# A change to a kernel

A Trainium2 kernel in raw Bass. Each change is traced through the code before it is run; then its result is given, and at the end why.

## The inputs

From the reference program:

~~~python
kernel_name = 'mk_decoder_preln_d2_seqx_r4_f2d535'
~~~

The reference program's inputs, by name, type and shape:

~~~text
x: float32 [8, 256, 256]
ctx_1024: float32 [8, 256, 256]
mask_SxS2_ik0: int32 [256, 256]
L0_attn_W_Q: float32 [256, 1024]
L0_attn_b_Q: float32 [1024]
L0_attn_W_K: float32 [256, 256]
L0_attn_b_K: float32 [256]
L0_attn_W_V: float32 [256, 256]
L0_attn_b_V: float32 [256]
L0_attn_sink_scalars: float32 [64]
L0_attn_v_nulls: float32 [4, 256]
L0_attn_W_O: float32 [4, 256, 256]
L0_attn_W_O_bias: float32 [4, 256]
L0_xattn_Wq: float32 [256, 256]
L0_xattn_bq: float32 [256]
L0_xattn_Wk: float32 [256, 256]
L0_xattn_bk: float32 [256]
L0_xattn_Wv: float32 [256, 256]
L0_xattn_bv: float32 [256]
L0_xattn_scale: float32 [1, 1, 256]
L0_ffn_Wq: float32 [16, 64, 256]
L0_ffn_Wk: float32 [16, 64, 256]
L0_ffn_Wv: float32 [8, 64, 256]
L0_ffn_Ws: float32 [16, 8, 256]
L0_ffn_Wd: float32 [16, 8, 256]
L0_ffn_Wo: float32 [8, 256, 64]
L1_attn_context: float32 [2, 512, 192]
L1_attn_Wq: float32 [256, 1024]
L1_attn_Wk: float32 [192, 1024]
L1_attn_Wv: float32 [192, 1024]
L1_attn_Wout: float32 [1024, 256]
L1_attn_bout: float32 [256]
L1_xattn_w_q: float32 [256, 1024]
L1_xattn_w_k: float32 [256, 1024]
L1_xattn_w_v: float32 [256, 1024]
L1_xattn_out_w: float32 [256, 1024]
L1_xattn_out_b: float32 [256]
L1_ffn_w_in: float32 [1024, 256]
L1_ffn_w_out: float32 [256, 512]
L1_ffn_w1: float32 [1024, 256]
L1_ffn_w2: float32 [8, 256, 512]
L1_ffn_wg: float32 [2, 256]
L1_ffn_we: float32 [8, 256]
L1_ffn_gb: float32 [2]
L1_ffn_eb: float32 [8]
~~~

## The kernel

This version passes the check below. Parts that the changes do not touch are left out, as marked.

~~~python
from contextlib import ExitStack
import itertools
import math
import numpy as np
import concourse.bass as bass
from concourse import mybir
F32 = mybir.dt.float32
I32 = mybir.dt.int32
F32R = mybir.dt.float32r
ALU = mybir.AluOpType
ACT = mybir.ActivationFunctionType
AX = mybir.AxisListType
P = 128
B, T, D = 8, 256, 256
TILES = B * T // P
TT = T // P
CC = D // P
LN_EPS = 1e-5
class Scope:
# ... lines 20 to 23 left out
    def sb(self, name, shape, dtype=F32):
        return self.stack.enter_context(self.nc.sbuf_tensor(f"{self.prefix}_{name}", shape, dtype))
    def sem(self, name):
        handle = Scope.semaphores.enter_context(self.nc.semaphore(f"{self.prefix}_{name}"))
        Scope.of_stage.append(handle)
        return handle
    def sems(self, name, n):
        return [self.sem(f"{name}{i}") for i in range(n)]
class Steps:
    def __init__(self, eng, sem, base=0, per=None):
        self.eng, self.sem, self.base, self.per, self.n = eng, sem, base, per, 0
# ... lines 35 to 37 left out
    def wait(self):
        self.eng.wait_ge(self.sem, self.base + self.n)
# ... lines 40 to 44 left out
def alone(eng, sem, value, passed):
    eng.wait_ge(sem, value)
    eng.sem_inc(passed, 1)
def chunked(w):
    return w.rearrange("(k p) n -> p k n", p=P)
def over_partitions(v, n):
    return v.rearrange("(a n) -> a n", a=1).to_broadcast([P, n])
HERE, AHEAD, OLD = "new", "ahead", "old"
def wait(eng, sem, value):
    if not isinstance(value, int) or value > 0:
        eng.wait_ge(sem, value)
def wait_alone(eng, sem, value, passed):
    if not isinstance(value, int) or value > 0:
        alone(eng, sem, value, passed)
# ... lines 59 to 69 left out
def split_product(pe, out, lhsT, rhs, start, stop):
    pe.matmul(out, lhsT[0], rhs[0], start=start, stop=False)
    pe.matmul(out, lhsT[0], rhs[1], start=False, stop=False)
    return pe.matmul(out, lhsT[1], rhs[0], start=False, stop=stop)
# ... lines 74 to 83 left out
        before = [run * len(range(r, TILES, LN_RING)) for r in range(LN_RING)]
# ... lines 85 to 95 left out
        block = stack.enter_context(nc.Block())
        @block.sync
        def _(sp):
            for dst, src in loads:
                sp.dma_start(dst, src).then_inc(loaded, 16)
        @block.vector
        def _(dve):
            step = Steps(dve, norm.own, run * (TILES + 3))
            step.did(dve.memset(eps[:], LN_EPS))
            for t in range(TILES):
                step.did(dve.bn_stats(stats[:, t, :], x_all[:, t, :]))
            step.wait()
            for t in range(TILES):
                ins = dve.bn_aggr(mean_var[:, t, :], stats[:, t, :])
            ins.then_inc(variance_ready, 1)
            dve.wait_ge(std_ready, run + 1)
            step.link(dve.reciprocal(rstd[:], std[:]))
            step.link(dve.scalar_tensor_tensor(shift[:], mean_var[:, :, 0], -1.0, rstd[:], ALU.mult, ALU.mult))
            for t in range(TILES):
                r, again = t % LN_RING, t // LN_RING
                wait(dve, transposed[r], before[r] + again)
                dve.tensor_scalar(xn[:, r, :], x_all[:, t, :], rstd[:, t:t + 1], shift[:, t:t + 1],
                                  ALU.mult, ALU.add).then_inc(normalised[r], 1)
        @block.tensor
        def _(pe):
            for t in range(TILES):
                r, again = t % LN_RING, t // LN_RING
                pe.wait_ge(normalised[r], before[r] + again + 1)
                wait(pe, copied[r], before[r] + again)
                for c in range(CC):
                    ins = pe.transpose(psT[:, r, c, :], xn[:, r, c * P:(c + 1) * P], ident[:])
                ins.then_inc(transposed[r], 1)
        @block.scalar
        def _(act):
            act.wait_ge(variance_ready, run + 1)
            act.activation(std[:], mean_var[:, :, 1], ACT.Sqrt, bias=eps[:, 0:1]).then_inc(std_ready, 1)
            for t in range(TILES):
                r, again = t % LN_RING, t // LN_RING
                act.wait_ge(transposed[r], before[r] + again + 1)
                act.activation(xnT_all[:, t // TT, :, t % TT * P:(t % TT + 1) * P], psT[:, r],
                               ACT.Copy).then_inc(copied[r], 1)
BR, NH, DH = 4, 16, 16
PAIRS_OF_HEADS, QUADS, SLOTS = NH // 2, NH // 4, 3
PAIR_RING = 4
COLS = T + P
# ... lines 141 to 168 left out
def attention0(nc, norm, x_all, xnT_all, ident, psum, a):
    with ExitStack() as stack:
        s = Scope(nc, stack, "a0")
        wq, wqs = s.sb("wq", [P, CC, BR * D]), s.sb("wqs", [P, CC, BR * D])
        wk, wks, wv = s.sb("wk", [P, CC, D]), s.sb("wks", [P, CC, D]), s.sb("wv", [P, CC, D])
        wo = s.sb("wo", [P, BR * CC, D])
# ... lines 175 to 184 left out
        bo = s.sb("bo", [P, BR, D])
# ... lines 186 to 196 left out
        ctx = s.sb("ctx", [P, BR * TT, NH, DH + 1])
        total = s.sb("total", [P, BR * TT, NH])
        ctxn = s.sb("ctxn", [P, TT, BR * NH, DH])
        ctxT = s.sb("ctxT", [P, TT, 8, P])
        psS = [psum[:, 2 * x:2 * x + 2, :].rearrange("p k n -> p (k n)") for x in range(SLOTS)]
        loaded, v_x_here = s.sem("loaded"), s.sem("v_x_here")
# ... lines 203 to 215 left out
        consts, passed, own = s.sem("consts"), s.sem("passed"), s.sem("own_setup")
        loads = [(wk[:], chunked(a["wk"])), (wks[:], chunked(a["wks"])), (wv[:], chunked(a["wv"])),
# ... lines 218 to 224 left out
        block = stack.enter_context(nc.Block())
        @block.sync
        def _(sp):
            with sp.Fori(0, B) as b:
                sp.wait_ge(v_done, b)
                sp.dma_start(xnT[:], xnT_all[:, bass.ds(b, 1), :, :]).then_inc(v_x_here, 16)
        @block.tensor
        def _(pe):
            pe.wait_ge(loaded, 16 * len(loads))
            def score_slot(bb, step, x):
# ... lines 235 to 241 left out
                rows = [slice(32 * (u % 8 // 2), 32 * (u % 8 // 2) + 32) for u in heads]
# ... lines 243 to 258 left out
            def sum_half(b, quad, half, bank):
# ... lines 260 to 266 left out
                for tile in range(TT):
                    for h4 in range(4):
                        branches = w[:, (2 * k + h4 % 2) % PAIR_RING, h4 // 2, 2 * half:2 * half + 2, :]
                        out = psum[VCOLS * h4:VCOLS * h4 + VCOLS, bank, :].rearrange("p (r t) -> p r t", r=2)
                        cols, to = (slice(0, T), out) if tile == 0 else (slice(T, COLS), out[:, :, P:T])
# ... lines 272 to 401 left out
        def _(pool):
# ... lines 403 to 408 left out
            def body(b, new, ahead, old):
                exists = {HERE: new, AHEAD: ahead, OLD: old}
                per_batch = PAIRS_OF_HEADS * SLOTS
                for step, x in itertools.product(range(PAIRS_OF_HEADS), range(EVEN_POINTS)):
# ... lines 413 to 460 left out
                    if old and (step, x) == (5, 0):
                        x_b = x_all[:, bass.ds((b - 1) * TT, TT), :]
                        pool.tensor_tensor(x_b, x_b, bo[:, 0:1, :].to_broadcast([P, TT, D]), ALU.add).then_inc(x_biased, 1)
            over_batches(pool, body)
        @block.vector
        def _(dve):
            dve.wait_ge(loaded, 16 * len(loads))
# ... lines 468 to 479 left out
            dve.tensor_scalar(bo[:, 0, :], bo[:, 0, :], 1.0 / BR, None, ALU.mult).then_inc(consts, 1)
# ... lines 481 to 531 left out
            def threshold(quad, head):
# ... lines 533 to 535 left out
                for r in range(BR):
                    part = w[:, (2 * k + pair) % PAIR_RING, h, r, :]
# ... lines 538 to 575 left out
def linear_attention(nc, norm, x_all, xnT_all, ident, psum, a):
    with ExitStack() as stack:
        s = Scope(nc, stack, "x0")
        wq, wk, wv = (s.sb(n, [P, CC, D]) for n in ("wq", "wk", "wv"))
# ... lines 580 to 584 left out
        xnT, ctxT = s.sb("xnT", [P, CC, T]), s.sb("ctxT", [P, CC, T])
# ... lines 586 to 593 left out
        loaded, x_here, ctx_here = s.sem("loaded"), s.sem("x_here"), s.sem("ctx_here")
        consts, own_setup, own_act, passed = s.sem("consts"), s.sem("own_setup"), s.sem("own_act"), s.sem("passed")
# ... lines 596 to 601 left out
        loads = [(wq[:], chunked(a["wq"])), (wk[:], chunked(a["wk"])), (wv[:], chunked(a["wv"])),
# ... lines 603 to 606 left out
        block = stack.enter_context(nc.Block())
        @block.sync
        def _(sp):
            with sp.Fori(0, B) as b:
                sp.wait_ge(projected, b * 3)
                sp.dma_start(xnT[:], xnT_all[:, bass.ds(b, 1), :, :]).then_inc(x_here, 16)
                sp.dma_start(ctxT[:], a["ctxT"][bass.ds(b * D, D), :].rearrange("(k p) n -> p k n", p=P))\
                  .then_inc(ctx_here, 16)
        @block.tensor
        def _(pe):
            pe.wait_ge(loaded, 16 * len(loads))
# ... lines 618 to 658 left out
        def _(act):
            act.wait_ge(consts, 1)
            step = Steps(act, own_act)
            act.preload_act_table_set("natural_log_exp_and_others")
            step.link(act.activation(scale_e[:], scale_e[:], ACT.Exp))
            step.link(act.activation(scale_e[:], scale_e[:], ACT.Ln, bias=1.0))
            act.preload_act_table_set("sqrt_and_others")
            def body(b, new, ahead, old):
                if new:
                    act.wait_ge(squared, b + 1)
                    act.wait_ge(cubed, b + 1)
                    for i in range(2 * TT):
                        ins = act.activation(f2[:, i, :], f3[:, i, :], ACT.Square, accum_out=norm6[:, i:i + 1])
                    ins.then_inc(sixth, 1)
                    act.wait_ge(ratio_ready, b + 1)
                    act.activation(factor[:], factor[:], ACT.Sqrt).then_inc(factor_ready, 1)
                    act.wait_ge(factor_ready, b + 1)
                    for i, done in ((TT, None), (TT + 1, k_scaled), (0, None), (1, q_scaled)):
                        ins = act.activation(f3[:, i, :], f3[:, i, :], ACT.Copy, scale=factor[:, i:i + 1])
                        if done:
                            ins.then_inc(done, 1)
                if ahead:
                    act.wait_ge(features_raw, b + 2)
                    for i in range(2 * TT):
                        ins = act.activation(f2[:, i, :], f[:, i, :], ACT.Square, accum_out=norm2[:, i:i + 1])
                    ins.then_inc(squared, 1)
            over_batches(act, body)
        @block.gpsimd
        def _(pool):
            def body(b, new, ahead, old):
                if old:
                    alone(pool, o_made, b, passed)
                    x_b = x_all[:, bass.ds((b - 1) * TT, TT), :]
                    pool.tensor_tensor(x_b, x_b, o[:], ALU.add).then_inc(x_added, 1)
            over_batches(pool, body)
        @block.vector
        def _(dve):
            dve.wait_ge(loaded, 16 * len(loads))
# ... lines 697 to 766 left out
def top2(dve, step, v, mask, work, red, rev, groups):
    wide = lambda r: r.unsqueeze(2).to_broadcast([P, groups, 8])
    eq, rest = work
    for rank in range(2):
        src = v if rank == 0 else rest
# ... lines 772 to 782 left out
SH, SDH, SE = 16, 64, 8
SG = SH * SE
# ... lines 785 to 788 left out
KO = SE * SDH // P
# ... lines 790 to 811 left out
def top2_rank(dve, step, rank, v, mask, work, red, rev, groups):
    wide = lambda r: r.unsqueeze(2).to_broadcast([P, groups, 8])
    eq, rest = work
    src = v if rank == 0 else rest
# ... lines 816 to 825 left out
def switch_attention(nc, norm, x_all, xnT_all, ident, psum, a, ended):
    with ExitStack() as stack:
        s = Scope(nc, stack, "f0")
        wg, wv = s.sb("wg", [P, CC, 2 * SG]), s.sb("wv", [P, CC, SE * SDH])
        wq, wk = s.sb("wq", [P, CC, SH * SDH]), s.sb("wk", [P, CC, SH * SDH])
        wo = s.sb("wo", [P, KO, D])
# ... lines 832 to 834 left out
        loaded = s.sem("loaded")
        loads = [(wg[:], chunked(a["wg"])), (wv[:], chunked(a["wv"])), (rev[:], over_partitions(a["rev"], 8)),
# ... lines 837 to 860 left out
        stored, blocks_here, picks_here, blank = (s.sem(n) for n in ("stored", "blocks_here", "picks_here", "blank"))
# ... lines 862 to 869 left out
        block = stack.enter_context(nc.Block())
# ... lines 871 to 874 left out
        def _(sp):
            sp.dma_start(xnT[:], xnT_all[:, 0]).then_inc(x_here, 16)
            def body(b, more):
                rows = bass.ds(b * T, T)
                sp.wait_ge(chosen, b + 1)
                wait(sp, mixed, b * MIXES)
                sp.dma_start(mix_rows[rows].rearrange("(t p) e h -> p t (e h)", p=P), mix[:].rearrange("p t e h -> p t (e h)"))\
                  .then_inc(stored, 16)
                sp.dma_start(pick_rows[rows].rearrange("(t p) m j e -> p t (m j e)", p=P), pick[:]).then_inc(stored, 16)
                sp.wait_ge(pv_taken, b * TT + TT)
                if more:
                    sp.dma_start(xnT[:], xnT_all[:, bass.ds(b + 1, 1), :, :]).then_inc(x_here, 16)
                sp.dma_start(pv_rows[rows].rearrange("(t p) e d -> p t (e d)", p=P), pv[:]).then_inc(stored, 16)
                sp.wait_ge(stored, b * 48 + 48)
                sp.wait_ge(blank, 2)
                sp.dma_start(pv_groups[:], pv_rows[rows].rearrange("(g k) e d -> (k e) g d", k=GROUP)).then_inc(blocks_here, 16)
                for k in range(GROUP):
                    sp.dma_start(mix_blocks[k * SE:(k + 1) * SE, :, k, :],
                                 mix_rows[rows].rearrange("(g k) e h -> k e g h", k=GROUP)[k]).then_inc(blocks_here, 16)
                wait(sp, u_ready, b * TT)
                for k in range(GROUP):
                    sp.dma_start(pick_blocks[k * SPAIRS:(k + 1) * SPAIRS, :, k, :, :].rearrange("p g j e -> p g (j e)"),
                                 pick_rows[rows].rearrange("(g k) m j e -> k m g (j e)", k=GROUP)[k]).then_inc(picks_here, 16)
            body(0, True)
            with sp.Fori(0, B - 2) as i:
                body(i + 1, True)
            body(B - 1, False)
        @block.gpsimd
        def _(pool):
            for sem in ended:
                pool.sem_clear(sem)
            pool.memset(mix_blocks[:], 0.0).then_inc(blank, 1)
            pool.memset(pick_blocks[:], 0.0).then_inc(blank, 1)
            def body(b, new, ahead, old):
                scaling = list(units(b, 1, new, old, SPAIRS))
                for p in range(SPAIRS):
                    if scaling[p]:
                        k, n = scaling[p]
                        alone(pool, inverted, n + 1, pool_passed)
                        for h in range(2):
                            for t in range(TT):
                                w = weights[:, k % WRING, h, t, :]
                                ins = pool.tensor_scalar(w, w, sums[:, k, h, t:t + 1], None, ALU.mult)
                        ins.then_inc(scaled, 1)
            over_batches(pool, body)
        @block.tensor
        def _(pe):
            pe.wait_ge(loaded, 16 * len(loads))
# ... lines 923 to 990 left out
            def body(b, new, ahead, old):
# ... lines 992 to 999 left out
                for p in range(SPAIRS):
                    n = b * SPAIRS + p
                    if new:
# ... lines 1003 to 1005 left out
                        for t in range(TT):
                            for h in range(2):
                                rows = slice(SDH * h, SDH * h + SDH)
                                ins = pe.matmul(psum[:, S0 + h, t * T:(t + 1) * T], qT[rows, p, t * P:(t + 1) * P],
                                                kT[rows, p, :], start=True, stop=True)
# ... lines 1011 to 1041 left out
        def _(act):
            def body(b, new, ahead, old):
                exists = {HERE: new, AHEAD: ahead, OLD: old}
                turning = list(units(b, 2, new, old, SPAIRS))
                for p in range(SPAIRS):
                    n = b * SPAIRS + p
                    def take(kind, i, when, bank):
                        bb = b + batch_of[when]
                        if kind == "qk":
                            act.wait_ge(qk_ready, bb * QK_ITEMS + i + 1)
                            m = i // 2
                            act.activation((qT, kT)[i % 2][:, 2 * m:2 * m + 2, :],
                                           psum[:, bank, :].rearrange("p (j t) -> p j t", j=2),
                                           ACT.Copy, scale=(SDH ** -0.5 if i % 2 == 0 else 1.0)).then_inc(qk_taken, 1)
                        elif kind == "pv":
                            act.wait_ge(pv_ready, bb * TT + i + 1)
                            wait(act, stored, bb * 48)
                            act.activation(pv[:, i, :], psum[:, bank, :], ACT.Copy).then_inc(pv_taken, 1)
# ... lines 1060 to 1075 left out
                    if turning[p]:
# ... lines 1077 to 1079 left out
                        act.activation(turned_w[:, k % 2].rearrange("p h j t -> p h (j t)"), psum[:, T0:T0 + 2, :],
                                       ACT.Copy).then_inc(turned_taken, 1)
# ... lines 1082 to 1086 left out
        def _(dve):
            dve.wait_ge(loaded, 16 * len(loads))
            STEPS = TOP2_STEPS + 2
            def body(b, new, ahead, old):
# ... lines 1091 to 1093 left out
                def take(kind, i, when, bank):
# ... lines 1095 to 1100 left out
                    elif kind == "mix":
                        dve.wait_ge(mixed, bb * MIXES + i + 1)
                        tokens = slice(2 * i * GROUP, 2 * i * GROUP + 2 * GROUP)
# ... lines 1104 to 1158 left out
AH, AD = 8, 128
KEYS, CTX = 1024, 192
KB = KEYS // P
SHARPEN = 1.5
A1_PAIRS = AH * B
QUARTER = KEYS // 4
STAT_RING = 8
# ... lines 1166 to 1181 stand in the diff
        q_made, q_high, q_low = s.sem("q_made"), s.sem("q_high"), s.sem("q_low")
# ... lines 1183 to 1198 stand in the diff
            def project_kv(n):
                h, i = n // B, n % B
                if n >= B:
                    wait(pe, out_taken, n - B - 1)
                    wait(pe, kv_low, n)
                elif n >= 4:
# ... lines 1205 to 1215 stand in the diff
                                            wv[0:rows, c, h * AD:(h + 1) * AD], start=(c == 0), stop=(c == 1))
                ins.then_inc(kv_made, 1)
            def project_q(n):
                h, b = n // B, n % B
                if n >= B:
                    pe.wait_ge(kv_low, B)
                    pe.wait_ge(q_low, n)
# ... lines 1223 to 1231 stand in the diff
                h, b = n // B, n % B
                pe.wait_ge(q_low, n + 1)
                if b == 0:
                    pe.wait_ge(kv_low, (h + 1) * B)
                if u < 2:
# ... lines 1237 to 1239 left out
                for half in range(2):
                    cols = slice(half * 512, (half + 1) * 512)
                    ins = split_product(pe, psum[:, 2 * t + half, :], [z[:, h % 2, b, t * P:(t + 1) * P] for z in qT],
                                        [z[:, h % 2, cols] for z in kT], True, True)
# ... lines 1244 to 1252 left out
            def values(n):
                h = n // B
                pe.wait_ge(low_taken, 4 * n + 4)
                pe.wait_ge(q_low, min(n + 2 + B, A1_PAIRS))
                wait(pe, oT_ready, n)
                for j in range(KB):
                    ins = split_product(pe, psum[:, 6, 0:T], [z[:, h % 2, j, :] for z in v],
                                        [z[:, n % 2, j, :] for z in turned_w], j == 0, j == KB - 1)
# ... lines 1261 to 1271 stand in the diff
                project_q(n)
            for n in range(A1_PAIRS + 2):
                here = n < A1_PAIRS
                if here:
                    scores(2 * n)
                if 1 <= n <= A1_PAIRS:
# ... lines 1278 to 1280 left out
                if n + B < A1_PAIRS:
                    project_q(n + B)
                if here:
                    scores(2 * n + 1)
                    turn(2 * n)
                if 1 <= n <= A1_PAIRS:
                    values(n - 1)
                if n + B < A1_PAIRS:
# ... lines 1289 to 1294 stand in the diff
                    act.wait_ge(scored if n % B == 0 else summed, (n // B - 1) * B * (2 if n % B == 0 else 1))
                to = kT[0][:, n // B % 2, n % B * QUARTER:(n % B + 1) * QUARTER] if n % B < 4 else \
                    v[0][:, n // B % 2, 2 * (n % B - 4):2 * (n % B - 4) + 2, :].rearrange("p j d -> p (j d)")
                act.activation(to, kv_bank(n), ACT.Copy).then_inc(kv_high, 1)
            def q_hi(n):
                act.wait_ge(q_made, n + 1)
                wait(act, scored, 2 * (n - 2 * B + 1))
                act.activation(qT[0][:, n // B % 2, n % B, :], q_bank(n), ACT.Copy, scale=SHARPEN * AD ** -0.5).then_inc(q_high, 1)
            def high(u, half):
                act.wait_ge(turned, 2 * u + half + 1)
                wait(act, summed, u // TT - 1)
                act.activation(turned_w[0][:, u // TT % 2, 4 * half:4 * half + 4, u % TT * P:(u % TT + 1) * P],
                               psum[:, 4 + half, :].rearrange("p (j t) -> p j t", t=P), ACT.Copy).then_inc(high_taken, 1)
            def exps(u):
                act.wait_ge(max_ready, u + 1)
                wait(act, turned, 2 * (u - 1))
                wait(act, inverted, u - STAT_RING + 1)
                act.activation(weights[u % 2][:], psum[:, 2 * (u % 2):2 * (u % 2) + 2, :].rearrange("p a n -> p (a n)"),
                               ACT.Exp, bias=negmax[:, u % STAT_RING:u % STAT_RING + 1],
                               accum_out=sums[:, u % STAT_RING:u % STAT_RING + 1]).then_inc(exp_done, 1)
# ... lines 1315 to 1322 stand in the diff
                here = n < A1_PAIRS
                if n >= 1:
                    for half in range(2):
                        high(2 * n - 1, half)
                if here:
                    exps(2 * n)
                if n + B < A1_PAIRS:
# ... lines 1330 to 1333 left out
                    exps(2 * n + 1)
                if n >= 1:
                    take_oT(n - 1)
                if n + B < A1_PAIRS:
                    kv_hi(n + B)
# ... lines 1339 to 1349 stand in the diff
                          [z[:, n // B % 2, 2 * (n % B - 4):2 * (n % B - 4) + 2, :].rearrange("p j d -> p (j d)") for z in v])
                dve.tensor_tensor(lo, kv_bank(n), hi.bitcast(F32), ALU.subtract).then_inc(kv_low, 1)
            def q_lo(n):
                dve.wait_ge(q_high, n + 1)
                hi, lo = (z[:, n // B % 2, n % B, :] for z in qT)
                dve.scalar_tensor_tensor(lo, q_bank(n), SHARPEN * AD ** -0.5, hi.bitcast(F32), ALU.mult, ALU.subtract)\
# ... lines 1356 to 1361 left out
            def low(u, half):
                dve.wait_ge(high_taken, 2 * u + half + 1)
                hi, lo = (z[:, u // TT % 2, 4 * half:4 * half + 4, u % TT * P:(u % TT + 1) * P] for z in turned_w)
                dve.tensor_tensor(lo, psum[:, 4 + half, :].rearrange("p (j t) -> p j t", t=P), hi.bitcast(F32), ALU.subtract)\
# ... lines 1366 to 1370 left out
            def add_out(n):
                b = n % B
                dve.wait_ge(out_made, n + 1)
                dve.wait_ge(inverted, 2 * n + 2)
                if n < B:
                    dve.wait_ge(x_biased, b + 1)
                for t in range(TT):
                    x_t = x_all[:, b * TT + t, :]
# ... lines 1379 to 1385 stand in the diff
                here = n < A1_PAIRS
                if here:
                    row_max(2 * n)
                if 1 <= n <= A1_PAIRS:
                    for half in range(2):
# ... lines 1391 to 1393 left out
                    add_out(n - 2)
                if n + B < A1_PAIRS:
                    q_lo(n + B)
                if here:
                    row_max(2 * n + 1)
# ... lines 1399 to 1404 stand in the diff
PAIRS = CH // 2
MASKED = -1e9
PAIR_BESIDE = {0: [("qk", 6, HERE), ("v", 0, HERE)], 1: [("qk", 7, HERE), ("v", 1, HERE)],
               2: [("qk", 0, AHEAD), ("qk", 1, AHEAD)], 3: [("out", 0, OLD), ("out", 1, OLD)],
               4: [("v", 2, HERE), ("v", 3, HERE)], 5: [("qk", 2, AHEAD)],
# ... lines 1410 to 1413 left out
def cross_attention1(nc, norm, x_all, xnT_all, ident, psum, a):
    with ExitStack() as stack:
        s = Scope(nc, stack, "x1")
        HD = CH * CD
# ... lines 1418 to 1420 left out
        halves = lambda name, shape: [s.sb(f"{name}_{part}", [P] + shape, F32R) for part in ("hi", "lo")]
        wq, wk, wv = (halves(n, [CC, HD]) for n in ("wq", "wk", "wv"))
        wo, bo = halves("wo", [HD // P, D]), s.sb("bo", [P, D])
        mask = s.sb("mask", [P, TT, T])
        xT, ctxT, ctx_raw = halves("xT", [CC, T]), halves("ctxT", [2, CC, T]), s.sb("ctx_raw", [P, CC, T])
        qT, kT = ([s.sb(f"{n}_{part}", [P, PAIRS, T], F32R) for part in ("hi", "lo")] for n in ("qT", "kT"))
# ... lines 1427 to 1432 left out
        oT = halves("oT", [PAIRS, T])
        loaded, ctx_here, own_setup, passed = (s.sem(n) for n in ("loaded", "ctx_here", "own_setup", "passed"))
        qk_ready, qk_high, qk_taken, v_ready, v_taken = (
            s.sem(n) for n in ("qk_ready", "qk_high", "qk_taken", "v_ready", "v_taken"))
        scored, maxed, max_ready, exp_done, inverted, scaled, turned, turned_taken, summed, oT_ready = (
            s.sem(n) for n in ("scored", "maxed", "max_ready", "exp_done", "inverted", "scaled", "turned",
                               "turned_taken", "summed", "oT_ready"))
        w_high, w_low, x_high, x_low, ctx_high, ctx_low, oT_high = (
            s.sem(n) for n in ("w_high", "w_low", "x_high", "x_low", "ctx_high", "ctx_low", "oT_high"))
# ... lines 1442 to 1445 left out
        loads = [(raw[0], chunked(a["wq"])), (raw[1], chunked(a["wk"])), (raw[2], chunked(a["wv"])), (raw[3], chunked(a["wo"])),
                 (bo[:], over_partitions(a["bo"], D)), (mask_i, chunked(a["mask"]))]
        normalise(nc, norm, x_all, xnT_all, ident, psum, loads, loaded)
        block = stack.enter_context(nc.Block())
# ... lines 1450 to 1456 left out
        def _(sp):
            for b in range(B):
                if b >= 1:
                    sp.wait_ge(ctx_low, b)
                sp.dma_start(ctx_raw[:], a["ctxT"][b * D:(b + 1) * D, :].rearrange("(k p) n -> p k n", p=P))\
                  .then_inc(ctx_here, 16)
        @block.tensor
        def _(pe):
            def beside_pair(b, kind, i, when, new, ahead, old):
                bb = b + batch_of[when]
                if kind == "qk":
# ... lines 1468 to 1472 left out
                    if i % 2:
                        pe.wait_ge(w_low, 2)
                        pe.wait_ge(ctx_low, bb + 1)
                    else:
                        pe.wait_ge(w_low, 1)
                        pe.wait_ge(x_low, bb + 1)
                    for j in range(2):
                        lo = (i // 2 * 2 + j) * P
                        for c in range(CC):
                            ins = split_product(pe, qk_bank(i)[:, j * T:(j + 1) * T], [z[:, c, lo:lo + P] for z in (wq, wk)[i % 2]],
                                                [z[:, bb % 2, c, :] for z in ctxT] if i % 2 else [z[:, c, :] for z in xT], c == 0, c == CC - 1)
                    ins.then_inc(qk_ready, 1)
                elif kind == "v":
# ... lines 1486 to 1497 left out
                    for c in range(CC):
                        ins = split_product(pe, v_bank(i), [z[:, bb % 2, c, t * P:(t + 1) * P] for z in ctxT],
                                            [z[:, c, half * HALF:(half + 1) * HALF] for z in wv], c == 0, c == CC - 1)
                    ins.then_inc(v_ready, 1)
                else:
                    if i == 0:
                        pe.wait_ge(w_low, 4)
                        pe.wait_ge(oT_ready, bb * PAIRS + PAIRS)
# ... lines 1506 to 1508 left out
                    for k in range(PAIRS):
                        ins = split_product(pe, out_bank(i), [z[:, k, i * P:(i + 1) * P] for z in oT],
                                            [z[:, k, :] for z in wo], k == 0, k == PAIRS - 1)
                    ins.then_inc(out_ready, 1)
            def body(b, new, ahead, old):
                exists = {HERE: new, AHEAD: ahead, OLD: old}
                turning, valuing = list(units(b, 2, new, old, PAIRS)), list(units(b, 3, new, old, PAIRS))
                for p in range(PAIRS):
                    n = b * PAIRS + p
                    if new:
# ... lines 1519 to 1521 left out
                        for t in range(TT):
                            for k, (l, r) in enumerate(((0, 0), (0, 1), (1, 0))):
                                for h in range(2):
                                    rows = slice(CD * h, CD * h + CD)
                                    ins = pe.matmul(psum[:, S0 + h, t * T:(t + 1) * T], qT[l][rows, p, t * P:(t + 1) * P],
                                                    kT[r][rows, p, :], start=(k == 0), stop=(k == 2))
# ... lines 1528 to 1542 left out
                    if valuing[p]:
# ... lines 1544 to 1547 left out
                        wait(pe, oT_ready, n)
# ... lines 1549 to 1556 left out
        def _(act):
            act.wait_ge(loaded, 16 * len(loads))
            def weights_high(w, n):
                act.activation(w[0][:], raw[n], ACT.Copy).then_inc(w_high, 1)
            def x_split(bb):
                wait(act, qk_ready, (bb - 1) * QK + 7)
                act.activation(xT[0][:], xnT_all[:, bb], ACT.Copy).then_inc(x_high, 1)
            def ctx_split(bb):
                act.wait_ge(ctx_here, bb * 16 + 16)
                wait(act, v_ready, (bb - 1) * V)
                act.activation(ctxT[0][:, bb % 2], ctx_raw[:], ACT.Copy).then_inc(ctx_high, 1)
            def body(b, new, ahead, old):
                exists = {HERE: new, AHEAD: ahead, OLD: old}
                turning = list(units(b, 2, new, old, PAIRS))
                for p in range(PAIRS):
                    n = b * PAIRS + p
                    if b == -1 and p == 0:
                        weights_high(wq, 0)
                    if b == -1 and p == 1:
                        weights_high(wk, 1)
                    if b == -1 and p in (3, 4):
                        weights_high(wv if p == 3 else wo, p - 1)
# ... lines 1579 to 1590 left out
                    for kind, i, when in PAIR_BESIDE[p]:
                        if exists[when] and kind == "qk":
                            bb, m = b + batch_of[when], i // 2
                            act.wait_ge(qk_ready, bb * QK + i + 1)
                            act.activation((qT, kT)[i % 2][0][:, 2 * m:2 * m + 2, :],
                                           qk_bank(i).rearrange("p (j t) -> p j t", j=2),
                                           ACT.Copy, scale=scale_of[i % 2]).then_inc(qk_high, 1)
                    if turning[p]:
# ... lines 1599 to 1601 left out
                        act.activation(turned_w[:, k % 2].rearrange("p h j t -> p h (j t)"), psum[:, T0:T0 + 2, :],
                                       ACT.Copy).then_inc(turned_taken, 1)
            each_batch(act, body)
        @block.gpsimd
        def _(pool):
            def body(b, new, ahead, old):
                scaling = list(units(b, 1, new, old, PAIRS))
                for p in range(PAIRS):
                    if scaling[p]:
                        k, n = scaling[p]
                        alone(pool, inverted, n + 1, pool_passed)
                        for h in range(2):
                            for t in range(TT):
                                w = weights[:, k % WRING, h, t, :]
                                ins = pool.tensor_scalar(w, w, sums[:, k, h, t:t + 1], None, ALU.mult)
                        ins.then_inc(scaled, 1)
                    if old and p == 1:
                        x_b = x_all[:, bass.ds((b - 1) * TT, TT), :]
                        pool.tensor_tensor(x_b, x_b, bo[:].unsqueeze(1).to_broadcast([P, TT, D]),
                                           ALU.add).then_inc(x_biased, 1)
            pool.wait_ge(loaded, 16 * len(loads))
            each_batch(pool, body)
        @block.vector
        def _(dve):
            dve.wait_ge(loaded, 16 * len(loads))
# ... lines 1627 to 1629 left out
            def weights_low(w, n):
                dve.wait_ge(w_high, n + 1)
                dve.tensor_tensor(w[1][:], raw[n], w[0][:].bitcast(F32), ALU.subtract).then_inc(w_low, 1)
            def x_rest(bb):
                dve.wait_ge(x_high, bb + 1)
                dve.tensor_tensor(xT[1][:], xnT_all[:, bb], xT[0][:].bitcast(F32), ALU.subtract).then_inc(x_low, 1)
            def ctx_rest(bb):
                dve.wait_ge(ctx_high, bb + 1)
                dve.tensor_tensor(ctxT[1][:, bb % 2], ctx_raw[:], ctxT[0][:, bb % 2].bitcast(F32), ALU.subtract).then_inc(ctx_low, 1)
            def body(b, new, ahead, old):
                exists = {HERE: new, AHEAD: ahead, OLD: old}
                inverting, finishing = list(units(b, 1, new, old, PAIRS)), list(units(b, 3, new, old, PAIRS))
                for p in range(PAIRS):
# ... lines 1643 to 1668 left out
                    for kind, i, when in PAIR_BESIDE[p]:
# ... lines 1670 to 1672 left out
                        if kind == "qk":
                            m = i // 2
                            dve.wait_ge(qk_high, bb * QK + i + 1)
                            hi, lo = (part[:, 2 * m:2 * m + 2, :] for part in (qT, kT)[i % 2])
                            dve.scalar_tensor_tensor(lo, qk_bank(i).rearrange("p (j t) -> p j t", j=2), scale_of[i % 2],
                                                     hi.bitcast(F32), ALU.mult, ALU.subtract).then_inc(qk_taken, 1)
# ... lines 1679 to 1688 left out
                    if finishing[p]:
# ... lines 1690 to 1693 left out
                        dve.tensor_copy(oT[0][:, k, :], psum[:, O0, 0:T]).then_inc(oT_high, 1)
                        dve.wait_ge(oT_high, n + 1)
                        dve.tensor_tensor(oT[1][:, k, :], psum[:, O0, 0:T], oT[0][:, k, :].bitcast(F32), ALU.subtract)\
                           .then_inc(oT_ready, 1)
# ... lines 1698 to 1700 left out
def experts(nc, norm, x_all, xnT_all, ident, psum, a):
    with ExitStack() as stack:
# ... lines 1703 to 1711 left out
        pair = lambda name, shape: tuple(s.sb(f"{name}_{part}", [P] + shape, F32R) for part in ("hi", "lo"))
# ... lines 1713 to 1728 left out
        loaded, x_here, projected, silu_done, hidden_taken = (
            s.sem(n) for n in ("loaded", "x_here", "projected", "silu_done", "hidden_taken"))
        gates_ready, shifted, exp_done, own = s.sem("gates_ready"), s.sem("shifted"), s.sem("exp_done"), s.sem("own")
        routed_ready, routed_taken = s.sem("routed_ready"), s.sem("routed_taken")
        loads = [(wg[:], chunked(a["wg"])), (w_in[:], chunked(a["w_in"])), (w1[:], chunked(a["w1"])),
# ... lines 1734 to 1736 left out
        block = stack.enter_context(nc.Block())
# ... lines 1738 to 1743 left out
        def _(sp):
            sp.wait_ge(low, 1)
            sp.dma_start(w2[:], chunked(a["w2"])[:, KH // 2:KH, :]).then_inc(loaded, 16)
            with sp.Fori(0, B) as b:
                sp.wait_ge(low, b * (1 + NHID))
                sp.dma_start(xnT[:], xnT_all[:, bass.ds(b, 1), :, :]).then_inc(x_here, 16)
        @block.tensor
        def _(pe):
            pe.wait_ge(loaded, 16 * len(loads))
            with pe.Fori(0, B) as b:
# ... lines 1754 to 1777 left out
                for t in range(TT):
                    for r in range(NR):
# ... lines 1780 to 1786 left out
                        for k in range(KH):
                            cols = slice(0, D) if r == 0 else slice((r - 1) * 512, r * 512)
# ... lines 1789 to 1793 left out
        def _(act):
            act.wait_ge(loaded, 16 * len(loads))
            def round_hidden(b, n):
                act.wait_ge(hidden_taken, b * NHID + n + 1)
                act.activation(hidden_hi[:, n // KH, n % KH, :], hidden[:, n % 4, :], ACT.Copy).then_inc(high, 1)
            for n, (w, (hi, lo)) in enumerate(split):
                if n == WS - 1:
                    act.wait_ge(loaded, 16 * (len(loads) + 1))
                act.activation(hi, w[:], ACT.Copy).then_inc(high, 1)
            with act.Fori(0, B) as b:
                act.wait_ge(x_here, b * 16 + 16)
                act.activation(xnT_hi[:], xnT[:], ACT.Copy).then_inc(high, 1)
                act.wait_ge(shifted, b + 1)
                act.activation(expd[:], logits[:], ACT.Exp).then_inc(exp_done, 1)
                for n in range(NHID):
                    act.wait_ge(projected, b * NHID + n + 1)
                    if n >= 2:
                        act.wait_ge(hidden_taken, b * NHID + n - 1)
                    act.activation(silu[:, n % 2, :], psum[:, 4 + n % 3, 0:T], ACT.Silu).then_inc(silu_done, 1)
                    if n >= 1:
                        round_hidden(b, n - 1)
                round_hidden(b, NHID - 1)
        @block.vector
        def _(dve):
            dve.wait_ge(loaded, 16 * len(loads))
            for n, (w, (hi, lo)) in enumerate(split):
                dve.wait_ge(high, n + 1)
                dve.tensor_tensor(lo, w[:], hi.bitcast(F32), ALU.subtract).then_inc(low, 1)
            with dve.Fori(0, B) as b:
                dve.wait_ge(high, x_split(b))
                dve.tensor_tensor(xnT_lo[:], xnT[:], xnT_hi[:].bitcast(F32), ALU.subtract).then_inc(low, 1)
# ... lines 1825 to 1835 left out
                dve.tensor_tensor(by_group(logits), by_group(logits),
                                  top[:, :, 1:1 + NGR].unsqueeze(3).to_broadcast([P, TT, NGR, PER_GROUP]),
                                  ALU.subtract).then_inc(shifted, 1)
                def hidden_rest(b, n):
                    dve.wait_ge(high, hidden_split(b, n))
                    dve.tensor_tensor(hidden_lo[:, n // KH, n % KH, :], hidden[:, n % 4, :],
                                      hidden_hi[:, n // KH, n % KH, :].bitcast(F32), ALU.subtract).then_inc(low, 1)
# ... lines 1843 to 1889 left out
def build(nc, inputs, out):
    with ExitStack() as stack:
# ... lines 1892 to 1894 left out
        xnT_all = s.sb("xnT_all", [P, B, CC, T])
        ident = s.sb("ident", [P, P])
        psum = stack.enter_context(nc.psum_tensor("psum", [P, 8, 512], F32))
# ... lines 1898 to 1901 left out
            def _(sp):
                sp.dma_start(ident[:], inputs["ident"]).then_inc(x_loaded, 16)
                sp.dma_start(x_all[:], inputs["x"].rearrange("b (t p) d -> p (b t) d", p=P)).then_inc(x_loaded, 16)
                sp.wait_ge(x_loaded, 32)
# ... lines 1906 to 1922 left out
            def _(sp):
                sp.dma_start(out.rearrange("b (t p) d -> p (b t) d", p=P), x_all[:]).then_inc(stored, 16)
                sp.wait_ge(stored, 16)
# ... lines 1926 to 1935 left out
def _layouts(n):
# ... lines 1937 to 1939 left out
    cols = {v: (np.arange(BR * NH)[:, None] * DH + p[None, :]).ravel() for v, p in (("", plain), ("s", swapped))}
# ... lines 1941 to 1991 left out
~~~

## The check

Each version is built for the chip and then run in the instruction-level simulator with its race detector on. The run must end, and the outputs must be finite and agree with the reference within bounds. A version can fail by a data race, a semaphore race, a deadlock, NaN or inf, wrong values, a read of memory that it has not written, or a refusal by the build. The simulator fills memory that was never written with NaN and refuses most reads of bytes that still belong to an earlier tile.

## Change 1, to the kernel above

~~~diff
--- before.py
+++ after.py
@@ -1166,16 +1166,18 @@
 def attention1(nc, norm, x_all, xnT_all, ident, psum, a):
     with ExitStack() as stack:
         s = Scope(nc, stack, "a1")
-        wq, wo = s.sb("wq", [P, CC, AH * AD]), s.sb("wo", [P, AH, D])
-        wk, wv = s.sb("wk", [P, 2, AH * AD]), s.sb("wv", [P, 2, AH * AD])
+        halves = lambda name, shape: [s.sb(f"{name}_{part}", [P] + shape, F32R) for part in ("hi", "lo")]
+        wraw, wparts = s.sb("wraw", [P, 2, 3, 2 * AD]), halves("wparts", [2, 3, 2 * AD])
+        wv = s.sb("wv", [P, 2, AH * AD])
         bo = s.sb("bo", [P, D])
-        ctxT = s.sb("ctxT", [P, 2, KEYS])
+        ctxT, ctx_parts = s.sb("ctxT", [P, 2, KEYS]), halves("ctx", [2, KEYS])
+        xT = halves("xT", [2, CC, T])
         kT = [s.sb(f"kT_{part}", [P, 2, KEYS], F32R) for part in ("hi", "lo")]
         v = [s.sb(f"v_{part}", [P, 2, KB, AD], F32R) for part in ("hi", "lo")]
         qT = [s.sb(f"qT_{part}", [P, 2, B, T], F32R) for part in ("hi", "lo")]
         weights = [s.sb(f"weights{i}", [P, KEYS]) for i in range(2)]
         turned_w = [s.sb(f"turned_w_{part}", [P, 2, KB, T], F32R) for part in ("hi", "lo")]
-        oT = s.sb("oT", [P, T])
+        oT = halves("oT", [T])
         negmax, sums, inv = s.sb("negmax", [P, STAT_RING]), s.sb("sums", [P, STAT_RING]), s.sb("inv", [P, STAT_RING])
         loaded, passed, x_biased = s.sem("loaded"), s.sem("passed"), s.sem("x_biased")
         kv_made, kv_high, kv_low = s.sem("kv_made"), s.sem("kv_high"), s.sem("kv_low")
@@ -1183,16 +1185,32 @@
         scored, max_ready, exp_done, inverted = s.sem("scored"), s.sem("max_ready"), s.sem("exp_done"), s.sem("inverted")
         turned, high_taken, low_taken = s.sem("turned"), s.sem("high_taken"), s.sem("low_taken")
         summed, oT_ready, out_made, out_taken = s.sem("summed"), s.sem("oT_ready"), s.sem("out_made"), s.sem("out_taken")
-        loads = []
-        for dst, src in ((ctxT, a["ctxT"]), (wk, a["wk"]), (wv, a["wv"])):
+        ctx_high, ctx_low, x_high, x_low, oT_high, blank = (
+            s.sem(n) for n in ("ctx_high", "ctx_low", "x_high", "x_low", "oT_high", "blank"))
+        in_high, in_low, in_here, wo_high, wo_low, wo_here = (
+            s.sem(n) for n in ("in_high", "in_low", "in_here", "wo_high", "wo_low", "wo_here"))
+        def in_loads(h):
+            cols, to = slice(h * AD, (h + 1) * AD), wraw[:, h % 2]
+            return [(to[:, 0].rearrange("p (c n) -> p c n", c=CC), chunked(a["wq"])[:, :, cols]),
+                    (to[:, 1, 0:AD], a["wk"][0:P, cols]), (wraw[0:CTX - P, h % 2, 1, AD:2 * AD], a["wk"][P:CTX, cols])]
+        loads = in_loads(0) + [(wraw[:, 0, 2], chunked(a["wo"])[:, 0, :])]
+        for dst, src in ((ctxT, a["ctxT"]), (wv, a["wv"])):
             loads += [(dst[:, 0, :], src[0:P, :]), (dst[0:CTX - P, 1, :], src[P:CTX, :])]
-        loads += [(wq[:], chunked(a["wq"])), (wo[:], chunked(a["wo"])), (bo[:], over_partitions(a["bo"], D))]
+        loads += in_loads(1) + [(wraw[:, 1, 2], chunked(a["wo"])[:, 1, :]), (bo[:], over_partitions(a["bo"], D))]
         normalise(nc, norm, x_all, xnT_all, ident, psum, loads, loaded)
         block = stack.enter_context(nc.Block())
         def kv_bank(n):
             return psum[:, 2 * n % 8, 0:T] if n < B else psum[:, 7, 0:T]
         def q_bank(n):
             return psum[:, (2 * n + 1) % 8, 0:T] if n < B else psum[:, 6, T:2 * T]
+        @block.sync
+        def _(sp):
+            for h in range(2, AH):
+                sp.wait_ge(in_low, h - 1)
+                for dst, src in in_loads(h):
+                    sp.dma_start(dst, src).then_inc(in_here, 16)
+                sp.wait_ge(wo_low, h - 1)
+                sp.dma_start(wraw[:, h % 2, 2], chunked(a["wo"])[:, h, :]).then_inc(wo_here, 16)
         @block.tensor
         def _(pe):
             pe.wait_ge(loaded, 16 * len(loads))
@@ -1205,11 +1223,14 @@
                     pe.wait_ge(kv_low, n - 3)
                 if n == B:
                     pe.wait_ge(q_low, B)
+                if i == 0:
+                    pe.wait_ge(in_low, h + 1)
+                    pe.wait_ge(ctx_low, 2)
                 for j in range(1 if i < 4 else 2):
                     for c, rows in enumerate((P, CTX - P)):
                         if i < 4:
-                            ins = pe.matmul(kv_bank(n), wk[0:rows, c, h * AD:(h + 1) * AD],
-                                            ctxT[0:rows, c, i * QUARTER:(i + 1) * QUARTER], start=(c == 0), stop=(c == 1))
+                            ins = split_product(pe, kv_bank(n), [z[0:rows, h % 2, 1, c * AD:(c + 1) * AD] for z in wparts],
+                                                [z[0:rows, c, i * QUARTER:(i + 1) * QUARTER] for z in ctx_parts], c == 0, c == 1)
                         else:
                             lo = (2 * (i - 4) + j) * P
                             ins = pe.matmul(kv_bank(n)[:, j * AD:(j + 1) * AD], ctxT[0:rows, c, lo:lo + P],
@@ -1223,9 +1244,11 @@
                     wait(pe, oT_ready, n - B - 1)
                 elif n >= 4:
                     pe.wait_ge(q_low, n - 3)
+                pe.wait_ge(in_low, h + 1)
+                pe.wait_ge(x_low, n + 1)
                 for c in range(CC):
-                    ins = pe.matmul(q_bank(n), wq[:, c, h * AD:(h + 1) * AD], xnT_all[:, b, c, :],
-                                    start=(c == 0), stop=(c == CC - 1))
+                    ins = split_product(pe, q_bank(n), [z[:, h % 2, 0, c * AD:(c + 1) * AD] for z in wparts],
+                                        [z[:, n % 2, c, :] for z in xT], c == 0, c == CC - 1)
                 ins.then_inc(q_made, 1)
             def scores(u):
                 n, t = u // TT, u % TT
@@ -1261,11 +1284,13 @@
                 ins.then_inc(summed, 1)
             def out(n):
                 h = n // B
+                pe.wait_ge(wo_low, h + 1)
                 pe.wait_ge(oT_ready, n + 1)
                 pe.wait_ge(kv_low, min(n + 2 + B, A1_PAIRS))
                 wait(pe, out_taken, n)
                 for t in range(TT):
-                    ins = pe.matmul(psum[:, 7, t * D:(t + 1) * D], oT[:, t * P:(t + 1) * P], wo[:, h, :], start=True, stop=True)
+                    ins = split_product(pe, psum[:, 7, t * D:(t + 1) * D], [z[:, t * P:(t + 1) * P] for z in oT],
+                                        [z[:, h % 2, 2, :] for z in wparts], True, True)
                 ins.then_inc(out_made, 1)
             for n in range(B):
                 project_kv(n)
@@ -1289,6 +1314,14 @@
                     project_kv(n + B)
         @block.scalar
         def _(act):
+            act.wait_ge(loaded, 16 * len(loads))
+            act.wait_ge(blank, 1)
+            act.activation(wparts[0][:, 0, 0:2, :], wraw[:, 0, 0:2, :], ACT.Copy).then_inc(in_high, 1)
+            for c, rows in enumerate((P, CTX - P)):
+                act.activation(ctx_parts[0][0:rows, c, :], ctxT[0:rows, c, :], ACT.Copy).then_inc(ctx_high, 1)
+            def x_hi(n):
+                wait(act, q_made, n - 1)
+                act.activation(xT[0][:, n % 2], xnT_all[:, n % B], ACT.Copy).then_inc(x_high, 1)
             def kv_hi(n):
                 act.wait_ge(kv_made, n + 1)
                 if n >= B and n % B in (0, 4):
@@ -1315,8 +1348,11 @@
             def take_oT(n):
                 act.wait_ge(summed, n + 1)
                 wait(act, out_made, n)
-                act.activation(oT[:], psum[:, 6, 0:T], ACT.Copy).then_inc(oT_ready, 1)
+                act.activation(oT[0][:], psum[:, 6, 0:T], ACT.Copy).then_inc(oT_high, 1)
+            x_hi(0)
             for n in range(B):
+                if n + 1 < B:
+                    x_hi(n + 1)
                 kv_hi(n)
                 q_hi(n)
             for n in range(A1_PAIRS + 1):
@@ -1339,11 +1375,63 @@
         @block.gpsimd
         def _(pool):
             alone(pool, loaded, 16 * len(loads), passed)
+            for par in range(2):
+                ins = pool.memset(wraw[CTX - P:P, par, 1, AD:2 * AD], 0.0)
+            ins.then_inc(blank, 1)
+            alone(pool, blank, 1, passed)
+            def split_in(h):
+                wait_alone(pool, kv_made, (h - 1) * B, passed)
+                wait_alone(pool, q_made, (h - 1) * B, passed)
+                wait_alone(pool, in_here, 16 * 3 * (h - 1), passed)
+                hi, lo = (z[:, h % 2, 0:2, :] for z in wparts)
+                pool.tensor_copy(hi, wraw[:, h % 2, 0:2, :]).then_inc(in_high, 1)
+                alone(pool, in_high, h + 1, passed)
+                pool.tensor_tensor(lo, wraw[:, h % 2, 0:2, :], hi.bitcast(F32), ALU.subtract).then_inc(in_low, 1)
+            def split_wo(h):
+                wait_alone(pool, out_made, (h - 1) * B, passed)
+                wait_alone(pool, wo_here, 16 * (h - 1), passed)
+                hi, lo = (z[:, h % 2, 2, :] for z in wparts)
+                pool.tensor_copy(hi, wraw[:, h % 2, 2, :]).then_inc(wo_high, 1)
+                alone(pool, wo_high, h + 1, passed)
+                pool.tensor_tensor(lo, wraw[:, h % 2, 2, :], hi.bitcast(F32), ALU.subtract).then_inc(wo_low, 1)
+            def split_x(n):
+                alone(pool, q_made, n - 1, passed)
+                hi, lo = (z[:, n % 2] for z in xT)
+                pool.tensor_copy(hi, xnT_all[:, n % B]).then_inc(x_high, 1)
+                alone(pool, x_high, n + 1, passed)
+                pool.tensor_tensor(lo, xnT_all[:, n % B], hi.bitcast(F32), ALU.subtract).then_inc(x_low, 1)
+            alone(pool, in_low, 1, passed)
+            split_in(1)
+            split_wo(0)
             for b in range(B):
                 x_b = x_all[:, b * TT:(b + 1) * TT, :]
                 pool.tensor_tensor(x_b, x_b, bo[:].unsqueeze(1).to_broadcast([P, TT, D]), ALU.add).then_inc(x_biased, 1)
+                if b == 2:
+                    split_x(B)
+            split_wo(1)
+            for n in range(A1_PAIRS):
+                h = n // B
+                if n % B == 3 and 1 <= h < AH - 1:
+                    split_wo(h + 1)
+                if n % B == 4 and h + 2 < AH:
+                    split_in(h + 2)
+                if n + 1 + B < A1_PAIRS:
+                    split_x(n + 1 + B)
         @block.vector
         def _(dve):
+            dve.wait_ge(in_high, 1)
+            dve.tensor_tensor(wparts[1][:, 0, 0:2, :], wraw[:, 0, 0:2, :], wparts[0][:, 0, 0:2, :].bitcast(F32),
+                              ALU.subtract).then_inc(in_low, 1)
+            for c, rows in enumerate((P, CTX - P)):
+                dve.wait_ge(ctx_high, c + 1)
+                dve.tensor_tensor(ctx_parts[1][0:rows, c, :], ctxT[0:rows, c, :], ctx_parts[0][0:rows, c, :].bitcast(F32),
+                                  ALU.subtract).then_inc(ctx_low, 1)
+            def x_rest(n):
+                dve.wait_ge(x_high, n + 1)
+                dve.tensor_tensor(xT[1][:, n % 2], xnT_all[:, n % B], xT[0][:, n % 2].bitcast(F32), ALU.subtract).then_inc(x_low, 1)
+            def take_oT(n):
+                dve.wait_ge(oT_high, n + 1)
+                dve.tensor_tensor(oT[1][:], psum[:, 6, 0:T], oT[0][:].bitcast(F32), ALU.subtract).then_inc(oT_ready, 1)
             def kv_lo(n):
                 dve.wait_ge(kv_high, n + 1)
                 hi, lo = ([z[:, n // B % 2, n % B * QUARTER:(n % B + 1) * QUARTER] for z in kT] if n % B < 4 else
@@ -1379,7 +1467,10 @@
                     i = (2 * n + t) % STAT_RING
                     ins = dve.scalar_tensor_tensor(x_t, psum[:, 7, t * D:(t + 1) * D], inv[:, i:i + 1], x_t, ALU.mult, ALU.add)
                 ins.then_inc(out_taken, 1)
+            x_rest(0)
             for n in range(B):
+                if n + 1 < B:
+                    x_rest(n + 1)
                 kv_lo(n)
                 q_lo(n)
             for n in range(A1_PAIRS + 2):
@@ -1399,6 +1490,8 @@
                     for half in range(2):
                         low(2 * n, half)
                     invert(2 * n)
+                if 1 <= n <= A1_PAIRS:
+                    take_oT(n - 1)
                 if n + B < A1_PAIRS:
                     kv_lo(n + B)
 CH, CD = 16, 64
~~~

### Trace

1. Hunks in order.
- SBUF: `wq`, `wo` and `wk` go. `wraw`, `wparts`, `ctx_parts`, `xT` and a two-part `oT` arrive.
- Twelve semaphores are added. `loads` is rebuilt from `in_loads(0)` and `in_loads(1)`.
- A sync block refills `wraw[:, h % 2]` for h = 2..7, incrementing `in_here` and `wo_here`.
- PE: the K, Q and output products become `split_product`, with waits on `in_low`, `ctx_low`, `x_low` and `wo_low`.
- ACT: splits weights 0 and the context, adds `x_hi`, and `take_oT` writes `oT[0]` and increments `oT_high`.
- Pool: memsets `wraw[64:128, par, 1, 128:256]`, and adds `split_in`, `split_wo` and `split_x`.
- DVE: the low halves, `x_rest`, and a `take_oT` that increments `oT_ready`.

2. Space. `wraw` is 6144 bytes, `wparts` 12288, `wv` 8192, `bo` 1024, `ctxT` 8192, `ctx_parts` 16384, `xT` 8192, `kT` 16384, `v` 16384, `qT` 32768, `weights` 8192, `turned_w` 32768, `oT` 2048 and the statistics 96. That makes 169056. `x_all`, `xnT_all` and `ident` add 33280, giving 202336. The Trainium skill, on SBUF, puts the usable size near 208 KiB, so about 10,500 bytes remain for the normalisation buffers. Their ring depth is left out, so the total cannot be formed. Nothing printed shows an overflow.

3. Shapes and first writes. `to[:, 0]` is [P, 256], viewed as [P, 2, 128], which matches `chunked(a["wq"])[:, :, cols]`. `wraw[0:64, h % 2, 1, 128:256]` takes 64 rows of `wk`. Does the full-partition copy of `wraw[:, 0, 0:2, :]` meet unwritten bytes? Rows 64..127 of that half come from the memset, and ACT has `act.wait_ge(blank, 1)`. Refills touch only rows 0..63 there, so the zeros persist. `ctx_parts` rows 64..127 of chunk 1 are never written, and PE reads `z[0:rows, c, ...]` with rows = 64. No read precedes its write. Pool operands are all SBUF, which is legal for that engine.

4. The output path. ACT `take_oT(n)` waits for `summed` n+1 and `out_made` n, and writes `oT[0]`. DVE waits for `oT_high` n+1, reads bank 6, and increments `oT_ready`. `values(n)` waits for `oT_ready` n before writing bank 6 again, so PE does not overtake DVE. `project_q(n)` waits for `oT_ready` n-B-1, which covers the other half of the bank. In trip n, DVE runs `take_oT(n-1)` after `row_max(2n+1)`, and ACT runs it after `exps(2n+1)`. No cycle appears in the printed lines.

5. `in_high` and `in_low` have two producers each. Pool runs `alone(pool, in_low, 1, passed)` before `split_in(1)`, so ACT's and DVE's single increments come first. The handover is ordered.

6. `x_high` also has two producers: ACT for n = 0..7 and Pool from n = 8. Is Pool's first increment ordered after ACT's last? `split_x(8)` waits only for `alone(pool, q_made, n - 1, passed)`, that is `q_made` ≥ 7. That value means `project_q(6)` is done. `project_q(6)` waits for `x_low` ≥ 7, produced by `x_rest(6)`, behind `x_hi(6)`. It also waits for `q_low` ≥ 3, which is older. `x_hi(7)` waits for `q_made` ≥ 6 and stands in ACT trip 6. Neither Pool nor PE has observed it when `q_made` reaches 7. The other Pool waits before it, on `loaded`, `in_low`, `in_high`, `wo_high` and `blank`, say nothing about `x_hi(7)`.
So `pool.tensor_copy(...).then_inc(x_high, 1)` for n = 8 and ACT's increment for n = 7 are unordered. With `x_high` at 7, either brings it to 8. DVE's `x_rest(7)` waits for `x_high` ≥ 8, so Pool's increment can satisfy it while `xT[0][:, 1]` is still unwritten for n = 7.

7. `x_low` repeats the pattern. Pool next waits for `x_high` ≥ 9, which needs both high copies done, but not `x_rest(7)`. Its subtraction may then raise `x_low` from 7 to 8 before DVE finishes 7. PE's `pe.wait_ge(x_low, n + 1)` for n = 7 can pass on that increment and read `xT[1][:, 1]` early. Program position (`b == 2`) only delays Pool by time; it orders nothing.

8. The refills. Sync for h = 2 waits for `in_low` ≥ 1 and issues three DMAs on `in_here`, then waits for `wo_low` ≥ 1. For h = 3 it waits for `in_low` ≥ 2, which `split_in(1)` supplies without looking at `in_here`, since 16 * 3 * 0 is skipped. Six DMAs can thus be in flight on `in_here` when `split_in(2)` waits for 48. The Trainium skill, on DMA, says completion is not FIFO per issuing engine, and that two in-flight DMAs on one semaphore let a later one's increments fill an earlier one's count. `wo_here` has the same shape: h = 3 is issued after `wo_low` ≥ 2, and `split_wo(1)` skips its `wo_here` wait, so the wait for 16 in `split_wo(2)` is ambiguous.

9. Progress of Pool. `split_in(2)` needs `kv_made` and `q_made` ≥ 8, both from the prologue. `split_wo(2)`, at n = 11, needs `out_made` ≥ 8, while x up to 18 is already split by n = 10; PE reaches `out(7)` near its trip 9, needing only `project_q(17)`. This does not deadlock.

10. Weighing. Arithmetic and shapes hold, and no hang is found. Two independent sets of waits can be met by the wrong increments: `x_high`/`x_low` at the ACT/DVE to Pool handover, and `in_here`/`wo_here` with two heads' refills in flight. Both are missing orderings whatever the timing. The data races they permit follow from the ambiguous semaphores. A semaphore race is the forecast report; an ordinary schedule might still give right numbers.

Verdict before the run: it fails with a semaphore race (chance of passing: 10 in 100).

### Result

The version failed with a semaphore race.

~~~text
SemaphoreRace: Pool (I-14913) increments semaphore 235:a1_x_high from 8 to 9 and is not ordered after DVE (I-15411)'s wait for it >= 8, which can be met by Activation (I-13142) (incremented it to 8) and also by this update: on hardware the wait may pass after either.
~~~

## Trying a fix

Steps 6 and 7 found this: Pool I-14913 is `split_x(8)`'s copy, DVE I-15411 waits in `x_rest(7)`, Activation I-13142 is `x_hi(7)`. A wait for `x_low` at n orders both handovers. Step 8's refills need each head's DMAs counted before the next head's.

~~~diff
--- before.py
+++ after.py
@@ -1208,7 +1208,9 @@
             for h in range(2, AH):
                 sp.wait_ge(in_low, h - 1)
+                wait(sp, in_here, 16 * 3 * (h - 2))
                 for dst, src in in_loads(h):
                     sp.dma_start(dst, src).then_inc(in_here, 16)
                 sp.wait_ge(wo_low, h - 1)
+                wait(sp, wo_here, 16 * (h - 2))
                 sp.dma_start(wraw[:, h % 2, 2], chunked(a["wo"])[:, h, :]).then_inc(wo_here, 16)
         @block.tensor
@@ -1397,4 +1399,5 @@
             def split_x(n):
                 alone(pool, q_made, n - 1, passed)
+                alone(pool, x_low, n, passed)
                 hi, lo = (z[:, n % 2] for z in xT)
                 pool.tensor_copy(hi, xnT_all[:, n % B]).then_inc(x_high, 1)
~~~

`x_low` ≥ 8 comes after `x_rest(7)`, hence after its wait on `x_high` and after every increment that PE's eighth wait counts. The refill waits do the same for `in_here` and `wo_here`. The prologue reaches `x_rest(7)` without `split_x(8)`, and the sync waits depend only on DMAs already issued, so no cycle arises. The risk left is a second fault in the lines not printed, or in the output path. A pass is likely. Chance of passing: 83 in 100.

The patched version passed the check.

The run passes with the `x_low` and refill waits in together, so no hunk is proven alone; the patched version was not run on a chip. By the code it cures the handover and keeps the change. It gives up overlap of `split_x(8)` with `x_rest(7)`, and of two heads' refills that share a semaphore. After n = 8 the `x_low` wait counts Pool's own increments; one wait for B before `split_x(B)` would order the handover.

## Why change 1 failed

The rule that decides the case is that of a wait for at least a count: an increment that the wait did not count is safe when it is ordered after the wait, or after the increments that the wait counted. Before the change nothing of this kind was needed here, since PE read `xnT_all` directly and no split copies of x changed hands.

By the code, the result on a chip could be wrong (not run): if Pool finishes first, DVE reads `xT[0][:, 1]` before ACT has finished writing it for batch 7, and a wrong low part can go into Q. The Trainium skill's architecture overview says engines synchronise only through semaphores, so issue position gives no protection.

The trace in hindsight. The forecast was right, by the real cause; step 6 decided it. Step 9's "PE reaches `out(7)` near its trip 9, needing only `project_q(17)`" rested on a left-out call. That call can only stand in lines 1278 to 1280, before the trip's `project_q(n + B)`, so in trip 9 it would need `project_q(16)`, not 17.

The failing run settles `x_high` only. Step 7's `x_low` and step 8's refill ambiguity are likely faults from the code and were not reported. The patched version closes both along with the reported fault, so its pass does not show that either would have been reported alone.

To carry over. When the increments of one semaphore pass from one engine to another, check that the new engine's first increment is ordered either after the consumer's wait for the old engine's last value, or after the increments that this wait counts. A wait on a related count that is one item behind, as `q_made` ≥ 7 is here, need not give either order.
